# A change to a kernel

A Trainium2 kernel in Tile. Each change is traced through the code before it is run; then its result is given, and at the end why.

## The inputs

From the reference program:

~~~python
kernel_name = 'mk_conv_attn_hybrid_d2_conv_nchw128_f0ea8f'
~~~

The reference program's inputs, by name, type and shape:

~~~text
x: float32 [4, 128, 64, 64]
L0_conv_w_off: float32 [18, 128, 3, 3]
L0_conv_b_off: float32 [18]
L0_conv_w_mask: float32 [9, 128, 3, 3]
L0_conv_b_mask: float32 [9]
L0_conv_weight: float32 [128, 128, 3, 3]
L0_conv_bias: float32 [128]
L1_attn_rx_theta: float32 [8]
L1_attn_ry_theta: float32 [8]
L1_attn_w_comb: float32 [128, 128]
L1_attn_b_comb: float32 [128]
L1_attn_w1: float32 [512, 8]
L1_attn_b1: float32 [512]
L1_attn_w2: float32 [128, 512]
L1_attn_b2: float32 [128]
L1_attn_g1: float32 [128]
L1_attn_beta1: float32 [128]
L1_attn_g2: float32 [128]
L1_attn_beta2: float32 [128]
L1_ffn_router_w: float32 [128, 8]
L1_ffn_router_b: float32 [8]
L1_ffn_expert_w: float32 [8, 128, 128]
L1_ffn_expert_b: float32 [8, 128]
~~~

## The kernel

This version passes the check below. Parts that the changes do not touch are left out, as marked.

~~~python
import math
from contextlib import ExitStack
import concourse.bass as bass
import concourse.tile as tile
from concourse import mybir
from concourse.masks import make_identity
from concourse._compat import with_exitstack
F32 = mybir.dt.float32
I32 = mybir.dt.int32
F32R = mybir.dt.float32r
AF = mybir.ActivationFunctionType
ALU = mybir.AluOpType
AX = mybir.AxisListType
PE = mybir.EngineType.PE
DVE = mybir.EngineType.DVE
SP = mybir.EngineType.SP
POOL = mybir.EngineType.Pool
PSUM = bass.MemoryType.PSUM
DRAM = bass.MemoryType.DRAM
P = 128
C = 128
HH = 64
WW = 64
NPOS = HH * WW
NBLK = NPOS // P
CH = 512
NCH = NPOS // CH
KK = 9
HEADS = 16
HD = 8
NGRP = 4
FFN = 512
NE = 8
TW = WW + 3
LO = -2.0
HI = HH + 0.5
ROUND = 12582912.0
LAG = 2
LOTS = ([range(8)], [range(8)], [range(4), range(4, 8)], [[c] for c in range(8)])
NP2 = 7
NV = 3
NF2 = 11
NST = 3
NET = 2
NCU = 2
QW = HD + 1
QG = 4 * QW
QL = QG + 23
QR = HEADS * QW + 23
PI2_A = 6.28125
PI2_B = 2.0 * math.pi - PI2_A
SIN = (-0.1666666596354223, 0.00833324210801853, -0.00019822735835019672, 2.6347445557912756e-06)
class Beside:
    STEP = 1.82
    RATE = 0.44
    LATE = 0.50
    def __init__(self):
        self.now = self.credit = self.dve = self.pool = self.bank = 0.0
        self.lock = None
        self.rate = self.RATE
        self.fills = 1
        self.queue = []
        self.deferred = []
    def later(self, when, emit):
        self.deferred.append((when, emit))
    def flush(self, until=None):
        while self.deferred:
            due = min(self.deferred, key=lambda d: d[0])
            if until is not None and due[0] > until:
                return
            self.deferred.remove(due)
            due[1]()
    def add(self, name, gen, rank, first=False):
        job = dict(name=name, gen=gen, rank=rank, late=not first, ready=self.now, need=None)
        if self._next(job):
            self.queue.append(job)
            self._sort()
    def _sort(self):
        self.queue.sort(key=lambda j: (j["rank"], j["late"]))
    def _next(self, job):
        job["need"] = next(job["gen"], None)
        return job["need"] is not None
    def _run(self, job):
        pe, dve, lat, hold, _ = job["need"]
        end = self.now
        if pe:
            end = self.now + 0.45 + pe
            self.credit -= pe
        if dve:
            self.dve = max(self.dve, end + (0.2 if pe else 0.0)) + dve
            end = self.dve
        if pe and hold is not None:
            self.bank = end
            self.lock = job if hold else None
        job["ready"] = end + lat if lat >= 0.0 and (pe or lat) else self.now
        self.floor = 0.0
        if not self._next(job):
            self.queue.remove(job)
        job["ready"] = max(job["ready"], self.floor)
    def _fits(self, job, backlog):
        pe, dve, lat, hold, after = job["need"]
        if max(job["ready"], after) > self.now + 0.3:
            return False
        if (dve or not pe) and self.dve - self.now > backlog:
            return False
        return not pe or hold is None or not (
            self.lock not in (None, job) or (self.lock is None and self.bank > self.now + 0.4)
        )
    def step(self, backlog):
        self.now += self.STEP
        self.flush(self.now)
        self.credit = min(self.credit + self.rate, self.RATE)
        for fills, limit in ((False, min(0.8, backlog)), (True, backlog), (False, backlog)):
            for _ in range(self.fills if fills else 8):
                job = next(
                    (j for j in self.queue
                     if (j["need"][0] > 0) == fills and self._fits(j, limit)), None
                )
                if job is None or (
                    fills and self.fills == 1 and self.credit - job["need"][0] < -self.LATE
                ):
                    break
                self._run(job)
    def rank(self, name, rank):
        for j in self.queue:
            if j["name"] == name:
                j["rank"] = rank
        self._sort()
    def has(self, name):
        return any(j["name"] == name for j in self.queue)
    def force(self, name):
        def begin(job):
            pe, dve, lat, hold, after = job["need"]
            return max(self.now, job["ready"], after, self.dve - 2.0, self.bank if pe else 0.0)
        jobs = [j for j in self.queue if j["name"] == name]
        if self.lock in jobs:
            jobs = [j for j in jobs if j is self.lock or not j["need"][0]]
        elif self.lock is not None:
            jobs = [self.lock]
        job = min(jobs, key=begin)
        self.now = begin(job)
        self.credit = 0.0
        self.flush(self.now)
        self._run(job)
    def gathered(self):
        self.pool = max(self.pool, self.now + 0.3) + 3.9
        return self.pool + 2.8
    def powered(self):
        self.pool = max(self.pool, self.dve + 0.2) + 1.1
        self.floor = self.pool + 0.3
    def drain(self, name=None):
        while True:
            self.flush()
            left = [j for j in self.queue if name is None or j["name"] == name]
            if not left:
                return
            job = left[0] if left[0]["need"][3] is None else self.lock or left[0]
            self._run(job)
FREE = -1.0
def need(pe=0.0, dve=0.0, lat=0.0, hold=False, after=0.0):
    return pe, dve, lat, hold, after
def ve(n, ops=1):
    return ops * (0.17 + n / 960.0)
MM256 = 0.44
MM128 = 0.23
def tr(n):
    return 0.13 + 0.115 * n
@with_exitstack
def kernel_body(
    ctx: ExitStack,
    tc: tile.TileContext,
    x: bass.AP,
    wom: bass.AP,
    bom: bass.AP,
    wconv: bass.AP,
    bconv: bass.AP,
    rx: bass.AP,
    ry: bass.AP,
    wcomb: bass.AP,
    w1: bass.AP,
    b1: bass.AP,
    w2: bass.AP,
    vecs: bass.AP,
    rw: bass.AP,
    rb: bass.AP,
    ew: bass.AP,
    eb: bass.AP,
    grid: bass.AP,
    gmean: bass.AP,
    out: bass.AP,
):
    nc = tc.nc
    NB = x.shape[0]
    xf = x.rearrange("b c h w -> b c (h w)")
    of = out.rearrange("b c h w -> b c (h w)")
    cpool = ctx.enter_context(tc.tile_pool(name="const", bufs=1))
    big = ctx.enter_context(tc.tile_pool(name="big", bufs=1))
    work = ctx.enter_context(tc.tile_pool(name="work", bufs=2))
    dram = ctx.enter_context(tc.tile_pool(name="table", bufs=1, space=DRAM))
    ps_s = ctx.enter_context(tc.tile_pool(name="ps_s", bufs=3, space=PSUM))
    ps_a = ctx.enter_context(tc.tile_pool(name="ps_a", bufs=1, space=PSUM))
    ps_m = ctx.enter_context(tc.tile_pool(name="ps_m", bufs=1, space=PSUM))
    beside = Beside()
    prepared = {}
    progress = {}
    featuring = []
    summed = []
    alone = []
    def misc(name):
        if alone:
            return ps_s.tile([P, 2, 512], F32, tag="sc", name=name)[:, 0, :]
        return ps_m.tile([P, 512], F32, tag="misc", name=name)
    def by_columns(dst, lhsT, rhs, start, stop):
        for c in range(0, P, 32):
            nc.tensor.matmul(
                dst[c : c + 32], lhsT=lhsT[:, c : c + 32], rhs=rhs, start=start, stop=stop
            )
    ident = cpool.tile([P, P], F32, name="ident")
    make_identity(nc, ident)
    expo = cpool.tile([P, 4], F32, name="expo")
    nc.vector.memset(expo, -0.5)
    not_yet = []
    def fill(t, ap, late):
        def emit():
            nc.scalar.dma_start(out=t, in_=ap)
        if late:
            not_yet.append(emit)
        else:
            emit()
    def load(ap, shape, name, late=False):
        t = cpool.tile(shape, F32, name=name)
        fill(t, ap, late)
        return t
    def load_bc(ap, n, name, late=False):
        t = cpool.tile([P, n], F32, name=name)
        fill(t, ap.to_broadcast([P, n]), late)
        return t
    gm = load(gmean, [P, P], "gm")
    NTAB = 2
    tabs = [dram.tile([TW * TW + 1, 2 * C], F32, name=f"tab{i}") for i in range(NTAB)]
    def borders(tab, queue):
        zero = work.tile([P, 4, 4, P], F32, tag="st", name="zero", bufs=NST)
        zero = zero.rearrange("p r h x -> p r (h x)")[:TW, :2, : 2 * C]
        nc.gpsimd.memset(zero, 0.0)
        tv = tab[: TW * TW].rearrange("(y x) c -> y x c", x=TW)
        queue.dma_start(out=tab[TW * TW :], in_=zero[:1, 0])
        for s in (0, TW - 2):
            queue.dma_start(out=tv[s : s + 2].rearrange("y x c -> x y c"), in_=zero)
            queue.dma_start(out=tv[2 : TW - 2, s : s + 2, :], in_=zero[: TW - 4])
    borders(tabs[0], nc.scalar)
    wom_sb = cpool.tile([P, KK, 32], F32, name="wom_sb")
    nc.vector.memset(wom_sb, 0.0)
    nc.scalar.dma_start(out=wom_sb[:, :, :27], in_=wom)
    bom_sb = cpool.tile([P, 1], F32, name="bom_sb")
# ... lines 255 to 265 left out
    vec_sb = cpool.tile([P, 6, C], F32, name="vec_sb")
# ... lines 267 to 269 left out
    rw_sb = cpool.tile([P, 32], F32, name="rw_sb")
# ... lines 271 to 275 left out
    w1_4 = work.tile([32, FFN], F32, tag="f2", name="w1_4", bufs=NF2)
    for i in range(4):
        fill(w1_4[HD * i : HD * (i + 1), :], w1, True)
    is_lo = cpool.tile([32, 1], F32, name="is_lo")
    is_hi = cpool.tile([32, 1], F32, name="is_hi")
    pick = ident[:32, :32].rearrange("p (r l d) -> p l r d", l=2, d=HD)
    w1_h = work.tile([32, FFN], F32R, tag="f2", name="w1_h", bufs=NF2)
    w1_x = cpool.tile([32, FFN], F32R, name="w1_x")
    down = cpool.tile([P, NE], F32, name="down")
# ... lines 285 to 303 left out
    def rsqrt(dst, var, eps, n, tag):
        t = work.tile([P, n], F32, tag=tag, name=tag)
        nc.vector.tensor_scalar(t, var, eps, None, ALU.add)
        beside.later(
            beside.dve, lambda: nc.gpsimd.tensor_tensor(dst, t, expo[:, :n], ALU.pow)
        )
        beside.powered()
    cry = cpool.tile([P, HD], F32, name="cry")
    cry_n = cpool.tile([P, HD], F32, name="cry_n")
    cry_r = cpool.tile([P, HD], F32, name="cry_r")
    def settle():
        nc.vector.tensor_reduce(is_hi, pick[:, 0], AX.XY, ALU.add)
        nc.vector.tensor_reduce(is_lo, pick[:, 1], AX.XY, ALU.add)
        nc.vector.tensor_copy(w1_h, w1_4)
        nc.vector.tensor_tensor(w1_4, w1_4, w1_h.bitcast(F32), ALU.subtract)
        nc.vector.tensor_scalar(w1_h, w1_h.bitcast(F32), is_hi, None, ALU.mult)
        nc.vector.scalar_tensor_tensor(w1_x, w1_4, is_lo, w1_h.bitcast(F32), ALU.mult, ALU.add)
        for _ in cosine(cry, ry_sb, cry_n, cry_r, 0.0):
            pass
    NFX = 1
    fxs = []
    for i in range(NFX):
        t = big.tile([P, 4, QR], F32, name=f"fx{i}")
        nc.gpsimd.memset(t, 0.0)
        h = t[:, :, : HEADS * QW].rearrange("p j (h d) -> p j h d", d=QW)
        nc.gpsimd.memset(h[:, :, :, HD : HD + 1], 1.0)
        fxs.append((t, h))
    def parked(shape, name, n=2):
        return [
            [dram.tile(shape, F32, name=f"{name}{i}_{c}") for c in range(NCH)] for i in range(n)
        ]
    x2d = parked([P, 4, C], "x2d", NB)
    fqd = parked([NGRP, P, 4, QL], "fqd")
    kTd = parked([P * NGRP, CH], "kTd")
    qTd = parked([P * NGRP, CH], "qTd")
    xtd = parked([P, 4, C], "xtd", NB)
    rdd = parked([HEADS, HD, CH // HD], "rdd", NB)
    atd = parked([NGRP, P, CH], "atd", NB)
    partd = [[dram.tile([P, CH], F32, name=f"part{g}_{c}") for c in range(NCH)] for g in range(NGRP)]
    smd = [dram.tile([32, KK, 4, 4, P], F32, name=f"smd{i}") for i in range(2)]
    etd = {}
    def group_norm(b, xc, got):
        st = work.tile([P, 8, 6], F32, tag="gn_st", name=f"gn_st{b}")
# ... lines 347 to 350 left out
        mv = work.tile([P, 2], F32, tag="gn_mv", name=f"gn_mv{b}")
# ... lines 352 to 355 left out
        mg = work.tile([P, 1], F32, tag="gn_mg", name=f"gn_mg{b}")
        nc.vector.tensor_copy(mg, pm[:, 0:1])
        d = work.tile([P, 1], F32, tag="gn_d", name=f"gn_d{b}")
# ... lines 359 to 363 left out
        rs = work.tile([P, 1], F32, tag="gn_rs", name=f"gn_rs{b}")
        rsqrt(rs, pv[:, 0:1], 1e-5, 1, "gn_t")
        got.extend((mg, rs))
    def spare(name):
        t = work.tile([P, 4, 4, P], F32, tag="et", name=name, bufs=NET)
        return t.rearrange("p r h x -> p (r h x)")
    def corner_table(b, xc, mg, rs, tab):
        tv = tab[: TW * TW].rearrange("(y x) (k c) -> y x k c", x=TW, c=C)
        for ch in range(NBLK // 8):
# ... lines 373 to 377 left out
            else:
                tok = work.tile([P, 3, 4 * C], F32, tag="v", name=f"tok{b}_{ch}", bufs=NV)
# ... lines 380 to 391 left out
            def put(ch=ch, tok=tok):
                for par in range(2):
                    for k in range(2):
                        y0 = 16 * ch + par + 2 - k
                        queue = nc.scalar if b == 0 and par == 1 and ch < 3 else nc.sync
                        queue.dma_start(
                            out=tv[y0 : y0 + 15 : 2, 2 : 2 + WW, k].rearrange("y x c -> x y c"),
                            in_=tok[WW * par : WW * (par + 1)],
                        )
            beside.later(beside.dve, put)
    def offsets(b, xn, idx, wt, rest):
        xn3 = xn.rearrange("p (h w) -> p h w", w=WW)
        HB = NBLK // 2
        def temp(name, n, half):
            return work.tile([P, HB, n], F32, tag="p2", name=f"{name}{b}_{half}", bufs=NP2)
        def products(half, got):
# ... lines 408 to 425 left out
            oc = work.tile([P, 512], F32, tag="p2", name=f"oc{b}_{half}", bufs=NP2)
# ... lines 427 to 456 left out
            def of_axis(t, a):
                return t.rearrange("p j (k a) -> p j k a", a=2)[:, :, :, a]
# ... lines 459 to 478 left out
    def deform(b, tab, idx, wt, rest):
        units = [
            (ch, kg, j) for ch in range(NCH) for kg in range(3) for j in range(4 * ch, 4 * ch + 4)
        ]
        ahead = []
        issued = 0
        def early(n):
            return b == 0 and n < 3 * 12
        def gather(last):
            nonlocal issued
            while issued < len(units) and issued <= last + (4 if early(issued) else 2):
# ... lines 490 to 494 left out
                else:
                    v = work.tile([P, 3, 4 * C], F32, tag="v", name=f"v{b}_{j}_{kg}", bufs=NV)
# ... lines 497 to 506 left out
        for n, (ch, kg, j) in enumerate(units):
# ... lines 508 to 524 left out
            if b == 0 and ch < 2:
                if n % 12 == 0:
                    while len(summed) < ch:
                        yield need(lat=0.5)
                    sT = big.tile([P, KK, CH], F32, tag="xs", name=f"sT_first{ch}")
# ... lines 530 to 533 left out
                def move(sT=sT, kg=kg, i=j % 4, pt=pt):
                    nc.vector.tensor_copy(
                        sT[:, 3 * kg : 3 * kg + 3, P * i : P * (i + 1)],
                        pt[:, : 3 * P].rearrange("p (k c) -> p k c", c=P),
                    )
# ... lines 539 to 549 left out
            if j % 4 == 0:
                beside.flush(sent)
                tr9 = work.tile([P, 4, 4, 4, 32], F32, tag="st", name=f"tr{b}_{ch}_{kg}", bufs=NST)
# ... lines 553 to 562 left out
            def put(ch=ch, kg=kg, tr9=tr9):
                for o in range(4):
                    nc.sync.dma_start(
                        out=smd[ch % 2][:, 3 * kg : 3 * kg + 3, :, o].rearrange(
                            "i k c n -> i (k c) n"
                        ),
                        in_=tr9[32 * o : 32 * (o + 1), :3].rearrange("p k c j t -> p (k c) (j t)"),
                    )
# ... lines 571 to 582 left out
    def convolved(b, ch, sT=None):
        xr = work.tile([P, CH], F32, tag="p2", name=f"xr{b}_{ch}", bufs=NP2)
        nc.sync.dma_start(out=xr, in_=xf[b, :, CH * ch : CH * (ch + 1)])
        in_order = sT is not None
        if not in_order:
            yield need(lat=2.5)
            sT = big.tile([P, KK, CH], F32, tag="xs", name=f"sT{b}_{ch}")
        def get(kg):
            for c in range(4):
                nc.sync.dma_start(
                    out=sT[32 * c : 32 * (c + 1), 3 * kg : 3 * kg + 3],
                    in_=smd[ch % 2][:, 3 * kg : 3 * kg + 3, c].rearrange("i k o n -> i k (o n)"),
                )
# ... lines 596 to 625 left out
        x2 = work.tile([P, 4, C], F32, tag="p2", name=f"x2_{b}_{ch}", bufs=NP2)
        nc.vector.tensor_copy(x2, pt.rearrange("p (i c) -> p i c", c=C))
        beside.later(beside.dve, lambda: nc.sync.dma_start(out=x2d[b][ch], in_=x2))
        mean = work.tile([P, 4], F32, tag="lt_m", name=f"mean{b}_{ch}")
        rstd = work.tile([P, 4], F32, tag="lt_r", name=f"rstd{b}_{ch}")
        yield from features(b, ch, x2, mean, rstd)
    def layer_norm_stats(src, mean, rstd, tag):
        mv = work.tile([P, 4, 2], F32, tag=f"{tag}_mv", name=f"{tag}_mv")
        for i in range(4):
            if i % 2 == 0:
                yield need(dve=2 * (ve(128) + 0.15))
            st = work.tile([P, 6], F32, tag=f"{tag}_st", name=f"{tag}_st", bufs=4)
            nc.vector.bn_stats(st, src[:, i, :])
            nc.vector.bn_aggr(mv[:, i, :], st)
        yield need(dve=0.2, lat=0.2)
        nc.vector.tensor_copy(mean, mv[:, :, 0])
        rsqrt(rstd, mv[:, :, 1], 1e-5, 4, f"{tag}_t")
    def normalized(dst, src, mean, rstd):
        for i in range(4):
            nc.vector.tensor_scalar(
                dst[:, i, :], src[:, i, :], mean[:, i : i + 1], rstd[:, i : i + 1],
                ALU.subtract, ALU.mult,
            )
    def features(b, ch, x2, mean, rstd):
        yield from layer_norm_stats(x2, mean, rstd, "lt")
        def temp(name, shape=(P, 4 * C), dt=F32):
            return work.tile(list(shape), dt, tag="p2", name=f"{name}{b}_{ch}", bufs=NP2)
# ... lines 653 to 676 left out
        def put_values():
            for g in range(NGRP):
                nc.sync.dma_start(out=fqd[b % 2][ch][g], in_=fx[:, :, QG * g : QG * g + QL])
        beside.later(beside.dve + 2.0, put_values)
        yield need(pe=tr(4), dve=ve(512, 2))
# ... lines 682 to 687 left out
        def put(part, fT):
            kd = kTd[b % 2][ch].rearrange("(h l r d) n -> l r h d n", l=2, r=2, d=HD)
            qd = qTd[b % 2][ch].rearrange("(h r l d) n -> l r h d n", l=2, r=2, d=HD)
            for rep in range(2):
                nc.sync.dma_start(out=kd[part, rep], in_=fT)
                nc.sync.dma_start(out=qd[part, rep], in_=fT)
# ... lines 694 to 697 left out
    def prepare(b):
        xs = big.tile([P, KK, CH], F32, tag="xs", name=f"xc{b}")
# ... lines 700 to 713 left out
        idx = work.tile([P, NBLK, KK], I32, tag="idx", name=f"idx{b}", bufs=1)
        wt = work.tile([P, NBLK, KK, 4], F32, tag="wt", name=f"wt{b}", bufs=1)
# ... lines 716 to 720 left out
    def bc4(v):
        return v[:, None, :].to_broadcast([P, 4, C])
    def temp2(name, shape=(P, 4, C)):
        return work.tile(list(shape), F32, tag="f2", name=name, bufs=NF2)
    def transposed(src, tag, got):
        yield need(pe=tr(4), dve=ve(512), lat=0.2)
        pt = misc(f"{tag}_ps")
        for i in range(4):
            nc.tensor.transpose(pt[:, P * i : P * (i + 1)], src[:, i, :], ident)
        t = temp2(f"{tag}T", (P, 512))
        nc.vector.tensor_copy(t, pt)
        got.append(t)
    def attention_out(b, ch, r, aT, a4):
# ... lines 734 to 746 left out
        m = work.tile([P, 4], F32, tag="ln_m", name=f"m1{b}_{ch}")
        rs = work.tile([P, 4], F32, tag="ln_r", name=f"r1{b}_{ch}")
# ... lines 749 to 754 left out
    def feed_forward(b, ch, x4, a4):
        z3 = [
            work.tile([P, 4, HD], F32, tag=f"zf{k}", name=f"zf{k}{b}_{ch}") for k in range(3)
# ... lines 758 to 762 left out
        zx = work.tile([P, 4, 4, HD], F32, tag="zx", name=f"zx{b}_{ch}")
# ... lines 764 to 774 left out
        zT = work.tile([32, 512], F32R, tag="f2", name=f"zT{b}_{ch}", bufs=NF2)
# ... lines 776 to 790 left out
                    yield need(pe=2 * MM128, dve=ve(512) if last else 0.0, lat=0.0 if last else FREE, hold=not last)
                if i == 0 and f == 0:
                    pf = misc(f"f_ps{b}_{ch}")
                by_columns(
                    pf[:, C * i : C * (i + 1)], hT[f][:, P * i : P * (i + 1)], w2_sb[:, f, :],
                    f == 0, f == FFN // P - 1,
                )
        nc.vector.tensor_tensor(a4, a4, pf.rearrange("p (i c) -> p i c", c=C), ALU.add)
        m = work.tile([P, 4], F32, tag="ln_m", name=f"m2{b}_{ch}")
        rs = work.tile([P, 4], F32, tag="ln_r", name=f"r2{b}_{ch}")
        yield from layer_norm_stats(a4, m, rs, "ln")
        yield need(dve=ve(128, 4))
        normalized(a4, a4, m, rs)
        yield need(dve=ve(512, 2))
        nc.vector.tensor_tensor(a4, a4, bc4(g2), ALU.mult)
        nc.vector.tensor_tensor(a4, a4, bc4(beta2), ALU.add)
        yield need(dve=ve(512))
        nc.vector.tensor_tensor(x4, x4, a4, ALU.add)
    def experts(b, ch, x4):
        m = work.tile([P, 4], F32, tag="ln_m", name=f"m3{b}_{ch}")
        rs = work.tile([P, 4], F32, tag="ln_r", name=f"r3{b}_{ch}")
        yield from layer_norm_stats(x4, m, rs, "ln")
        yield need(dve=ve(128, 4), lat=0.2)
        u = temp2(f"u{b}_{ch}")
        normalized(u, x4, m, rs)
        got = []
        yield from transposed(u, f"u{b}_{ch}", got)
        uT = got.pop()
        def small(name, n=NE):
            return work.tile([P, 4, n] if n > 1 else [P, 4], F32, tag=name, name=f"{name}{b}_{ch}")
        def bcx(t):
            return t[:, :, None].to_broadcast([P, 4, NE])
        lg, ex, eq, gt = small("lg"), small("ex"), small("eq"), small("gt")
        mx, sm = small("mx", 1), small("sm", 1)
        down4 = down[:, None, :].to_broadcast([P, 4, NE])
        yield need(pe=MM128, dve=ve(128), lat=0.2)
        pl = misc(f"l_ps{b}_{ch}")
        for i in range(4):
            nc.tensor.matmul(
                pl[32 * i : 32 * (i + 1), :P], lhsT=rw_sb, rhs=uT[:, P * i : P * (i + 1)],
                start=True, stop=True,
            )
        lT = work.tile([P, P], F32, tag="lT", name=f"lT{b}_{ch}")
        nc.vector.tensor_copy(lT, pl[:, :P])
        yield need(pe=tr(1), dve=ve(32, 3), lat=2.0)
        pt = misc(f"lt_ps{b}_{ch}")
        nc.tensor.transpose(pt[:, :P], lT, ident)
        nc.vector.tensor_tensor(
            lg, pt[:, :P].rearrange("p (i e) -> p i e", e=32)[:, :, :NE],
            rb_sb[:, None, :].to_broadcast([P, 4, NE]), ALU.add,
        )
        nc.vector.tensor_reduce(mx, lg, AX.X, ALU.max)
        nc.vector.tensor_tensor(lg, lg, bcx(mx), ALU.subtract)
        nc.scalar.activation(ex, lg, AF.Exp)
        for rnd in range(2):
            yield need(dve=ve(32, 7), lat=0.2)
            nc.vector.tensor_reduce(mx, ex, AX.X, ALU.max)
            nc.vector.tensor_tensor(eq, ex, bcx(mx), ALU.is_equal)
            nc.vector.tensor_tensor(eq, eq, down4, ALU.mult)
            nc.vector.tensor_reduce(sm, eq, AX.X, ALU.max)
            nc.vector.tensor_tensor(eq, bcx(sm), down4, ALU.is_equal)
            if rnd == 0:
                nc.vector.tensor_tensor(gt, ex, eq, ALU.mult)
                nc.vector.scalar_tensor_tensor(ex, eq, -2.0, ex, ALU.mult, ALU.add)
            else:
                nc.vector.tensor_tensor(lg, ex, eq, ALU.mult)
                nc.vector.tensor_tensor(gt, gt, lg, ALU.add)
        yield need(dve=ve(32, 3), lat=0.2)
        nc.vector.tensor_reduce(sm, gt, AX.X, ALU.add)
        nc.vector.reciprocal(sm, sm)
        nc.vector.tensor_tensor(gt, gt, bcx(sm), ALU.mult)
        yield need(pe=tr(4), dve=ve(512), lat=0.2)
        pg = misc(f"g_ps{b}_{ch}")
        for i in range(4):
            nc.tensor.transpose(pg[:NE, P * i : P * (i + 1)], gt[:, i, :], ident)
        gT = temp2(f"gT{b}_{ch}", (NE, 512))
        nc.vector.tensor_copy(gT, pg[:NE, :])
        for i in range(4):
            if i % 2 == 0:
                yield need(pe=2 * MM128, dve=ve(512) if i else 0.0, lat=FREE, hold=not i)
            if i == 0:
                pb = misc(f"eb_ps{b}_{ch}")
            nc.tensor.matmul(
                pb[:, C * i : C * (i + 1)], lhsT=gT[:, P * i : P * (i + 1)], rhs=eb_sb,
                start=True, stop=True,
            )
        nc.vector.tensor_tensor(x4, x4, pb.rearrange("p (i c) -> p i c", c=C), ALU.add)
        for i in range(4):
            ws = [temp2(f"eo{b}_{ch}_{i}_{hf}") for hf in range(2)]
            for hf in range(2):
                for part in range(2):
                    yield need(pe=MM256, dve=ve(512) if part else 0.0, lat=FREE, hold=not part)
                    if part == 0:
                        pe = misc(f"e_ps{b}_{ch}_{i}_{hf}")
                    e0 = 4 * hf + 2 * part
                    by_columns(
                        pe[:, 256 * part : 256 * (part + 1)], uT[:, P * i : P * (i + 1)],
                        ew_sb[:, e0 : e0 + 2, :].rearrange("p e c -> p (e c)"), True, True,
                    )
                nc.vector.tensor_tensor(
                    ws[hf], pe.rearrange("p (e c) -> p e c", c=C),
                    gt[:, i, 4 * hf : 4 * (hf + 1), None].to_broadcast([P, 4, C]), ALU.mult,
                )
            yield need(dve=ve(512))
            w = ws[0]
            nc.vector.tensor_tensor(w, w, ws[1], ALU.add)
            yield need(dve=ve(256) + ve(128, 2), lat=0.2)
            nc.vector.tensor_tensor(w[:, :2, :], w[:, :2, :], w[:, 2:4, :], ALU.add)
            nc.vector.tensor_tensor(w[:, 0, :], w[:, 0, :], w[:, 1, :], ALU.add)
            nc.vector.tensor_tensor(x4[:, i, :], x4[:, i, :], w[:, 0, :], ALU.add)
        got = []
        yield from transposed(x4, f"y{b}_{ch}", got)
        y = got.pop()
        beside.later(
            beside.dve,
            lambda: nc.sync.dma_start(out=of[b, :, CH * ch : CH * (ch + 1)], in_=y),
        )
    def finish(b, ch):
        x4 = temp2(f"x4_{b}_{ch}")
        nc.sync.dma_start(out=x4, in_=x2d[b][ch])
        rows = atd[b][ch].rearrange("g (h d) n -> (g h) d n", d=32)
        aT = temp2(f"aT{b}_{ch}", (P, CH))
        nc.sync.dma_start(out=aT, in_=rows[:, :HD])
        rd = work.tile([P, CH // HD], F32, tag="rd", name=f"rd{b}_{ch}")
        nc.sync.dma_start(out=rd, in_=rows[:, HD].rearrange("h (q n) -> h q n", q=HD))
        r = temp2(f"r{b}_{ch}")
        nc.sync.dma_start(out=r, in_=xtd[b][ch])
        yield need(lat=4.0)
        yield need(dve=0.6, lat=0.1)
        nc.vector.reciprocal(rd, rd)
        yield need(lat=3.5)
        nc.sync.dma_start(out=rdd[b][ch].rearrange("h q n -> (h q) n"), in_=rd)
        yield need(lat=6.0)
        a4 = temp2(f"a4_{b}_{ch}")
        nc.sync.dma_start(
            out=a4.rearrange("p i c -> p (i c)"),
            in_=rdd[b][ch].rearrange("h q n -> h (q n)")[:, None, :].to_broadcast([HEADS, HD, CH]),
        )
        yield from attention_out(b, ch, r, aT, a4)
        yield from feed_forward(b, ch, x4, a4)
        yield from experts(b, ch, x4)
    def park_context(b, g, sc, cu):
        def put():
            nc.sync.dma_start(out=atd[b][sc][g], in_=cu)
            groups[b, sc] = groups.get((b, sc), 0) + 1
            if groups[b, sc] == NGRP:
                done.append((b, sc))
                if len(active) < 2:
                    beside.add("finish", finishing(), 1 + len(active))
        beside.later(beside.dve, put)
    def park_sums(g, sc, cu):
        def put():
            nc.sync.dma_start(out=partd[g][sc], in_=cu)
            storing.discard((g, sc))
        storing.add((g, sc))
        beside.later(beside.dve, put)
    def turn(es, run, t):
        b, g, sc = runs[run][:3]
        st = work.tile([P, 4, 4, P], F32, tag="st", name=f"st{run}_{t}", bufs=NST)
        beside.dve = max(beside.dve, beside.now + 0.9)
        for pr in range(2):
            nc.vector.transpose(
                out=st[:, :, 2 * pr : 2 * pr + 2, :].rearrange("p o h (q j) -> p o (h q) j", j=32),
                in_=es[pr].rearrange("p h (q o i) -> p o (h q) i", o=4, i=32),
            )
            beside.dve += ve(1024)
        slot = etd_slot(g, sc, t)
        def put():
            nc.sync.dma_start(
                out=slot.rearrange("p o x -> p (o x)"), in_=st.rearrange("p o h x -> p (o h x)")
            )
            turning.discard((g, sc, t))
        turning.add((g, sc, t))
        beside.later(beside.dve, put)
    def etd_slot(g, sc, t):
        key = g, t // 4 % 3, t // 4 - sc, t % 4
        if key not in etd:
            etd[key] = dram.tile([P, 4, 4 * P], F32, name="etd" + "_".join(map(str, key)))
        return etd[key]
    room = [NET]
    asking = []
    def granted(emit):
        if room[0]:
            room[0] -= 1
            emit()
        else:
            asking.append(emit)
    def returned():
        if asking:
            asking.pop(0)()
        else:
            room[0] += 1
    def fetch_values(run):
        b, g, _ = runs[run][:3]
        for giver in takes[run]:
            q = work.tile([P, 4, QL], F32, tag="qv", name=f"qv{run}_{giver}", bufs=2)
            nc.sync.dma_start(
                out=q.rearrange("p t x -> p (t x)"),
                in_=fqd[b % 2][giver][g].rearrange("(o i) t x -> i o (t x)", o=4),
            )
            values[run, giver] = q
    def fetch(run, giver, kt):
        _, g, sc = runs[run][:3]
        t = 4 * sc + kt
        if (g, giver, t) in turning:
            beside.flush()
        e = work.tile([P, 4, 4, P], F32, tag="et", name=f"et{run}_{giver}_{kt}", bufs=NET)
        nc.sync.dma_start(
            out=e.rearrange("p r h x -> p r (h x)"),
            in_=etd_slot(g, giver, t).rearrange("(r i) o x -> i o r x", i=32),
        )
        fetched[run, giver, kt] = e, beside.now + 16.0
    def from_turned(run, acc):
        for giver in takes[run]:
            qv = values.pop((run, giver)).rearrange("p t x -> p (t x)")
            for kt in range(4):
                while (run, giver, kt) not in fetched:
                    yield need(lat=1.0)
                e, landed = fetched.pop((run, giver, kt))
                for half in range(2):
                    yield need(pe=MM256, hold=None, after=landed)
                    for t in (2 * half, 2 * half + 1):
                        for h in range(4):
                            at = QL * t + QW * h
                            nc.tensor.matmul(
                                acc[32 * h : 32 * (h + 1), P * kt : P * (kt + 1)],
                                lhsT=qv[:, at : at + 32],
                                rhs=e[:, :, h, 32 * t : 32 * (t + 1)],
                                start=False, stop=False,
                            )
                returned()
    keys, queries, values = {}, {}, {}
    turning, storing = set(), set()
    landing = {}
    fetched = {}
    groups, done, active = {}, [], []
    def finishing():
        active.append(True)
        while done:
            yield from finish(*done.pop(0))
        active.pop()
    def load_keys(key, slot):
        b, g, c = key
        k = work.tile([P, CH], F32R, tag=f"kT{slot}", name=f"kT{b}_{g}_{c}", bufs=1)
        nc.sync.dma_start(out=k.bitcast(F32), in_=kTd[b % 2][c][P * g : P * (g + 1)])
        q = work.tile([P, 4, QL], F32, tag=f"qf{slot}", name=f"qf{b}_{g}_{c}", bufs=1)
        nc.sync.dma_start(out=q, in_=fqd[b % 2][c][g])
        keys[key] = (k, q)
        landing[key] = beside.now + 8.0
    def load_queries(run):
        b, g, sc = runs[run][:3]
        if run not in queries and (b, sc) in prepared:
            q = work.tile([P, CH], F32R, tag="qT", name=f"qT{run}", bufs=3)
            nc.sync.dma_start(out=q.bitcast(F32), in_=qTd[b % 2][sc][P * g : P * (g + 1)])
            queries[run] = q
            landing[run] = beside.now + 4.0
    def scores(run, t):
        b, g = runs[run][:2]
        ps = [
            ps_s.tile([P, 2, 512], F32, tag="sc", name=f"sc{run}_{t}_{pr}") for pr in range(2)
        ]
        kT, qT = keys[b, g, t // 4][0], queries[run]
        for i in range(4):
            h = 32 * i
            nc.tensor.matmul(
                ps[i // 2][:, i % 2, :],
                lhsT=kT[h : h + 32, P * (t % 4) : P * (t % 4 + 1)],
                rhs=qT[h : h + 32, :],
                start=True, stop=True,
            )
        es = []
        for pr in range(2):
            e = work.tile([P, 2, 512], F32, tag="e", name=f"e{run}_{t}_{pr}", bufs=6)
            nc.scalar.activation(e, ps[pr], AF.Exp, scale=1.0 / math.sqrt(HD))
            es.append(e)
        return es
    def context(acc, run, t, es):
        b, g, _, ts, _ = runs[run]
        qf = keys[b, g, t // 4][1]
        for h in range(4):
            nc.tensor.matmul(
                acc[32 * h : 32 * (h + 1), :],
                lhsT=qf[:, t % 4, QW * h : QW * h + 32],
                rhs=es[h // 2][:, h % 2, :],
                start=(t == ts[0]), stop=(t == ts[-1]),
            )
    WHOLE, FIRST, MORE, LAST = range(4)
    runs = []
    gives, takes = set(), {}
    def gifts(b, g, sc):
        first = (4 if g == NGRP - 1 else 3) if b == 0 else 0
        return [sc + 1] if first <= sc < NCH - 1 else []
    def add_run(b, g, sc, chunks, kind):
        takes[len(runs)] = [i for i in range(sc) if sc in gifts(b, g, i)] if kind == WHOLE else []
        given = [4 * c + i for c in gifts(b, g, sc) for i in range(4)] if kind in (WHOLE, LAST) else []
        ts = [
            4 * c + i for c in chunks for i in range(4)
            if c not in takes[len(runs)] and 4 * c + i not in given
        ]
        length = len(ts) + len(given)
        for k, t in enumerate(given):
            ts.insert((k + 1) * length // (len(given) + 1), t)
            gives.add((len(runs), t))
        runs.append((b, g, sc, ts, kind))
    def extend(g, had, new, kind):
        for sc in had:
            add_run(0, g, sc, new, kind)
        for sc in new:
            add_run(0, g, sc, [*had, *new], FIRST)
    for c in range(2):
        for g in range(NGRP):
            extend(g, range(c), [c], MORE)
    for c in range(2, 4):
        for g in range(2):
            extend(g, range(c), [c], MORE)
    opening = len(runs)
    for g in range(2, NGRP):
        extend(g, range(2), [2, 3], MORE)
    for sc in range(4):
        add_run(0, NGRP - 1, sc, [4, 5], MORE)
    for g in (3, 0, 1, 2):
        for sc in range(4):
            add_run(0, g, sc, range(6 if g == 3 else 4, 8), LAST)
        for sc in range(4, 8):
            add_run(0, g, sc, range(NCH), WHOLE)
    for b in range(1, NB):
        for part in LOTS[b]:
            for g in range(NGRP):
                for sc in part:
                    add_run(b, g, sc, range(NCH), WHOLE)
    steps = [(run, t) for run, r in enumerate(runs) for t in r[3]]
    ends = [0]
    for r in runs:
        ends.append(ends[-1] + len(r[3]))
    of_batch = {runs[i][0]: ends[i + 1] for i in range(len(runs))}
    touched = {}
    for n, (run, t) in enumerate(steps):
        b, g, sc = runs[run][:3]
        touched.setdefault((b, g, t // 4), []).append(n)
    loads, held = [], {}
    for n, key in sorted((n, k) for k, ns in touched.items() for n in ns):
        if key in held.values():
            continue
        if len(held) < NCH:
            slot, after = len(held), -1
        else:
            def idle(slot):
                ns = touched[held[slot]]
                coming = [m for m in ns if m >= n]
                return (-min(coming[0] - n, 60) if coming else -60), max(m for m in ns if m < n)
            slot = min(held, key=idle)
            after = idle(slot)[1]
        held[slot] = key
        loads.append((key, slot, after, n))
    def load_next(n, wanted=()):
        for load in loads[:8]:
            key, slot, after, _ = load
            if key[:1] + key[2:] not in prepared or prepared[key[0], key[2]] > beside.now:
                continue
            if any(l[1] == slot for l in loads[: loads.index(load)]):
                continue
            if n > after + (0 if key in wanted else 1):
                loads.remove(load)
                load_keys(key, slot)
    def at_hand(step, n):
        run, t = steps[step]
        b, g, sc = runs[run][:3]
        wanted = [(b, g, t // 4)]
        def missing():
            return any(l[0] in wanted and l[3] <= step for l in loads)
        if missing():
            load_next(n, wanted)
        load_queries(run)
        if missing() or run not in queries:
            return False
        early = b == 0 and run < opening + 40
        return not early or max([landing[run]] + [landing[k] for k in wanted]) <= beside.now
    es = []
    n = issued = begun = 0
    beside.rate = 1.0
    with tc.manual_schedule(engines={PE, DVE, SP, POOL}):
        alone.append(True)
        beside.add("prepare", prepare(0), 2)
        while (0, 0) not in prepared:
            beside.force("prepare")
        beside.flush()
        alone.clear()
        while n < len(steps):
            if issued < len(steps) and issued <= n + LAG and at_hand(issued, n):
                es.append(scores(*steps[issued]))
                issued += 1
            elif issued <= n:
                if beside.has("prepare"):
                    beside.force("prepare")
                else:
                    beside.now += beside.STEP
                    beside.flush(beside.now)
                continue
            run, t = steps[n]
            b, g, sc, ts, kind = runs[run]
            following = runs[run + 1] if run + 1 < len(runs) else None
            at = n - ends[run]
            streaming = run < opening
            for m in (n, n + 1):
                if m < issued and steps[m] in gives:
                    gives.remove(steps[m])
                    turn(es[m - n], *steps[m])
            beside.fills = 3 if run < 12 else 1
            if streaming:
                backlog = 1.5
            else:
                backlog = 0.4 if at >= len(ts) - 3 else 3.2
            if b + 1 < NB:
                share = (n - begun) / (of_batch[b] - 80 - begun)
                beside.rank("prepare", 2 if progress.get(b + 1, 0.0) > share else 0.5)
            beside.step(backlog)
            if issued <= n + LAG and issued < len(steps) and at_hand(issued, n):
                continue
            load_next(n)
            if t == ts[0]:
                if kind in (MORE, LAST):
                    if (g, sc) in storing:
                        beside.flush()
                    cu = work.tile([P, 512], F32, tag="cu", name=f"cu{run}", bufs=NCU)
                    nc.sync.dma_start(out=cu, in_=partd[g][sc])
                if run == opening:
                    beside.rate = beside.RATE
                acc = ps_a.tile([P, 512], F32, tag="acc", name=f"acc{run}")
                if not beside.has("prepare") and b + 1 < NB and (b + 1, 0) not in prepared:
                    beside.rate = beside.RATE
                    begun = n
                    beside.add("prepare", prepare(b + 1), 2)
            if at == len(ts) - 1:
                beside.drain("turned")
            if following:
                if following[0] != b and at == 0:
                    beside.drain("prepare")
                if at == 1:
                    load_queries(run + 1)
                    if len(ts) <= 8 and run + 2 < len(runs):
                        load_queries(run + 2)
                if takes[run + 1] and at == len(ts) - 5:
                    fetch_values(run + 1)
                    for giver in takes[run + 1]:
                        for kt in range(4):
                            granted(lambda a=(run + 1, giver, kt): fetch(*a))
            context(acc, run, t, es.pop(0))
            n += 1
            if at == 0 and takes[run]:
                beside.add("turned", from_turned(run, acc), -1)
            if at < len(ts) - 1:
                continue
            beside.dve = max(beside.dve, beside.now + 1.9) + ve(512)
            if kind in (WHOLE, FIRST):
                cu = work.tile([P, 512], F32, tag="cu", name=f"cu{run}", bufs=NCU)
                nc.vector.tensor_copy(cu, acc)
            else:
                nc.vector.tensor_tensor(cu, cu, acc, ALU.add)
            if kind in (WHOLE, LAST):
                park_context(b, g, sc, cu)
            else:
                park_sums(g, sc, cu)
        alone.append(True)
        beside.drain()
def host_layout(i):
    import numpy as np
    def a(name):
        return np.asarray(i[name])
    def taps(w):
        return w.transpose(1, 2, 3, 0).reshape(C, KK, -1)
    def row(name):
        return a(name).reshape(1, -1)
    pos = np.arange(NPOS)
    tap = np.arange(KK)
    gy = (pos // WW - 1)[:, None] + (tap // 3)[None, :]
    gx = (pos % WW - 1)[:, None] + (tap % 3)[None, :]
    grid = np.stack([gy, gx], -1).reshape(NBLK, P, 18).transpose(1, 0, 2).astype(np.float32)
    ch = np.arange(C)
    gmean = (0.25 * (ch[:, None] // 4 == ch[None, :] // 4)).astype(np.float32)
    v = {
        "x": a("x"),
        "wom": np.concatenate([taps(a("L0_conv_w_off")), taps(a("L0_conv_w_mask"))], axis=2),
        "bom": np.concatenate([row("L0_conv_b_off"), row("L0_conv_b_mask")], axis=1).T,
        "wconv": taps(a("L0_conv_weight")),
        "bconv": row("L0_conv_bias"),
        "rx": row("L1_attn_rx_theta"),
        "ry": row("L1_attn_ry_theta"),
# ... lines 1278 to 1296 left out
def kernel(**inputs):
# ... lines 1298 to 1303 left out
    for name, t in host_layout(inputs).items():
        arrays[f"in_{name}_dram"] = t
        args.append(
            nc.dram_tensor(
# ... lines 1308 to 1311 left out
    args.append(nc.dram_tensor("out_0_dram", shape, F32, kind="ExternalOutput").ap())
# ... lines 1313 to 1317 left out
~~~

## The check

Each version is built for the chip and then run in the instruction-level simulator with its race detector on. The run must end, and the outputs must be finite and agree with the reference within bounds. A version can fail by a data race, a semaphore race, a deadlock, NaN or inf, wrong values, a read of memory that it has not written, or a refusal by the build. The simulator fills memory that was never written with NaN and refuses most reads of bytes that still belong to an earlier tile. Tile gives a tile its slot at its first write; tiles of one tag take their slots in the order in which the code first writes them, while other ready work may be reordered; a deadlock over slots is found when the kernel is built. The race detector takes semaphore waits and drains, with what follows from them, as order. Queue order serves between TensorE's matmuls and transposes, except in the row-tile case below; on another engine it does not order a compute instruction's write after an earlier compute instruction's read, whatever the distance. It also counts as data races, when nothing orders them, two engines on one PSUM bank and 32-partition quadrant, reads included; two matmuls from different row tiles of one tiling mode into one bank and quadrant; and two Pool instructions in which different Q7 cores both read or both write the same 16 partitions, the cores being counted from each operand's start partition. A wait on an engine's compute instruction covers its earlier compute instructions. Most reads of SBUF or PSUM bytes last written under another tensor's name are refused, padding included.

## Change 1, to the kernel above

~~~diff
--- before.py
+++ after.py
@@ -42,17 +42,18 @@
 NF2 = 11
 NST = 3
 NET = 2
+NQV = 4
 NCU = 2
 QW = HD + 1
 QG = 4 * QW
-QL = QG + 23
-QR = HEADS * QW + 23
+QL = QG
+QR = HEADS * QW
 PI2_A = 6.28125
 PI2_B = 2.0 * math.pi - PI2_A
 SIN = (-0.1666666596354223, 0.00833324210801853, -0.00019822735835019672, 2.6347445557912756e-06)
 class Beside:
     STEP = 1.82
-    RATE = 0.44
+    RATE = 0.5
     LATE = 0.50
     def __init__(self):
         self.now = self.credit = self.dve = self.pool = self.bank = 0.0
@@ -983,7 +984,7 @@
     def fetch_values(run):
         b, g, _ = runs[run][:3]
         for giver in takes[run]:
-            q = work.tile([P, 4, QL], F32, tag="qv", name=f"qv{run}_{giver}", bufs=2)
+            q = work.tile([P, 4, QG], F32, tag="qv", name=f"qv{run}_{giver}", bufs=NQV)
             nc.sync.dma_start(
                 out=q.rearrange("p t x -> p (t x)"),
                 in_=fqd[b % 2][giver][g].rearrange("(o i) t x -> i o (t x)", o=4),
@@ -1011,10 +1012,10 @@
                     yield need(pe=MM256, hold=None, after=landed)
                     for t in (2 * half, 2 * half + 1):
                         for h in range(4):
-                            at = QL * t + QW * h
+                            at = QG * t + QW * h
                             nc.tensor.matmul(
-                                acc[32 * h : 32 * (h + 1), P * kt : P * (kt + 1)],
-                                lhsT=qv[:, at : at + 32],
+                                acc[32 * h : 32 * h + QW, P * kt : P * (kt + 1)],
+                                lhsT=qv[:, at : at + QW],
                                 rhs=e[:, :, h, 32 * t : 32 * (t + 1)],
                                 start=False, stop=False,
                             )
@@ -1067,10 +1068,13 @@
     def context(acc, run, t, es):
         b, g, _, ts, _ = runs[run]
         qf = keys[b, g, t // 4][1]
+        flat = qf.rearrange("p t x -> p (t x)")
+        width = 32 if t == ts[0] else QW
         for h in range(4):
+            first = QG * (t % 4) + QW * h
             nc.tensor.matmul(
-                acc[32 * h : 32 * (h + 1), :],
-                lhsT=qf[:, t % 4, QW * h : QW * h + 32],
+                acc[32 * h : 32 * h + width, :],
+                lhsT=flat[:, first : first + width],
                 rhs=es[h // 2][:, h % 2, :],
                 start=(t == ts[0]), stop=(t == ts[-1]),
             )
@@ -1079,7 +1083,9 @@
     gives, takes = set(), {}
     def gifts(b, g, sc):
         first = (4 if g == NGRP - 1 else 3) if b == 0 else 0
-        return [sc + 1] if first <= sc < NCH - 1 else []
+        if not first <= sc < NCH - 1:
+            return []
+        return [sc + 1, sc + 2] if b > 0 and sc % 2 == 0 and sc < NCH - 2 else [sc + 1]
     def add_run(b, g, sc, chunks, kind):
         takes[len(runs)] = [i for i in range(sc) if sc in gifts(b, g, i)] if kind == WHOLE else []
         given = [4 * c + i for c in gifts(b, g, sc) for i in range(4)] if kind in (WHOLE, LAST) else []
~~~

### Trace

1. The hunks, in order.
 - Constants: `NQV = 4`. `QL` goes from 59 to 36 and `QR` from 167 to 144, which resizes `fx`, `fqd`, `qf` and `qv`. `RATE` becomes 0.5.
 - `fetch_values`: `qv` is `[P, 4, QG]` with 4 bufs.
 - `from_turned`: stride `QG`, weights 9 wide, 9 output rows per quadrant of `acc`.
 - `context`: a flat view of `qf`, width 32 at `ts[0]` and 9 later.
 - `gifts`: for b > 0 and even sc < 6, also `sc + 2`. This touches `takes`, `gives`, `ts`, `etd`, and the `st` and `et` tags.

2. Shapes after the padding goes. `put_values` reads `fx[:, :, QG * g : QG * g + QL]`. The last group gives 108:144, and `fx` is 144 wide, so it fits exactly. `h` covers `HEADS * QW` = 144, which `fx` gets from a memset to 0 and then ones in column `HD`. `fqd` is `[4, P, 4, 36]`, and both readers (`load_keys` and `fetch_values`) use 36. The lines of `features` that fill `fx` are partly left out; the printed `h` view sets their extent.

3. Does the wide first read run past `qf`? `flat` has 144 elements. With width 32, `first` = 36·(t%4) + 9h. At t%4 = 3 and h = 3 it would end at 167, so everything depends on `ts[0] % 4`. For b = 0 the runs start at chunk boundaries: 0, 4, 8, 16, 24. The LAST run with g < 3 and sc = 3 has gift [4] and chunks 4..7. Its bare list starts at 20, and the first insert goes to 16//5 = 3, so `ts[0]` = 20. For b > 0, insertion indices start at 32//9 = 3, 24//9 = 2 or 28//5 = 5, never 0. `ts[0]` is therefore the start of the first chunk neither taken nor given, always a multiple of 4. The widest read ends at 27 + 32 = 59. Narrow reads end at 108 + 27 + 9 = 144.

4. Are rows 9..31 of each `acc` quadrant defined when `nc.vector.tensor_copy(cu, acc)` reads all 128? The first context matmul covers 32 rows × 512 columns with `start=True`, once per h, so all 128 rows are written. Its extra weight columns come from the next head, or for h = 3 from the next t's block. All are finite, written by the `load_keys` DMA under `qf`'s own name. `finish` uses only `rows[:, :HD]` and `rows[:, HD]`, so rows 9..31 are discarded.

5. PSUM bits. The first matmul of each h clears and sets its own quadrant of the bank; later ones write rows 32h..32h+8 with no start. The Trainium skill's PSUM page gives `has_written` per quadrant × column, and under a per-element reading rows 0..8 were set as well. Both readings accumulate. `from_turned` is added only after `context` at `at == 0`, so it never precedes the start. The closing `stop` covers only 9 rows; the PSUM page says `last_mm` has no observable effect and that a synchronised partial read is allowed. Whether the builder objects to rows that never saw a stop is not shown.

6. Legality of nine columns: the outputs start at 0, 32, 64 and 96, which are quadrant starts. K stays 128, so there is one row tile and no pair of row tiles shares the bank. `lhsT` is fp32 `[128, 9]`, and the rhs free size is 512 or 4·32 = 128. These are legal by the Trainium skill's TensorE page.

7. Who gives and who takes, for b > 0?
 - gifts: 0→[1,2], 1→[2], 2→[3,4], 3→[4], 4→[5,6], 5→[6], 6→[7], 7→[].
 - takes: 1:[0], 2:[0,1], 3:[2], 4:[2,3], 5:[4], 6:[4,5], 7:[6].
 - Taken chunks leave `ts`, and `from_turned` loops over every giver and four kt. Each (query, key) pair is computed exactly once: run 2 has chunks 2..7 in `ts` and 0,1 turned.

 `scores` on the giver side uses the same symmetric exponent as before, now at distance 2; the transposes in `turn` do not depend on the distance.

8. Can an `etd` slot be overwritten before it is fetched? The key is `g, t//4 % 3, t//4 - sc, t % 4`. Distance 2 gives residues 2, 1, 0 for targets 2, 4, 6, all distinct. Distance 1 repeats every three targets: (1,1) serves targets 1, 4 and 7. Giver 3 writes for target 4 in a run later than run 1, whose fetches all finished by `beside.drain("turned")`. `LOTS` splits the parts, but for each g the order of sc among the runs that give or take stays ascending in all batches, and g is in the key. The next batch reuses a slot after target 5, 6 or 7 is consumed, or, at distance 2, after 2, 4, 6.

9. Is a tile turned before it is fetched? Fetching of run+1 begins at `at == len(ts) - 5`.
 - Run 0: length 32, 8 gifts at 3, 7, 10, 14, 17, 21, 24, 28. The fetch at 27 is for target 1, whose tiles lie at ≤ 14. The tile at 28 belongs to target 2, a later run.
 - Run 1: length 28, gifts at 5, 11, 16, 22, fetch at 23.
 - Run 2: length 24, gifts at 2, 5, 8, 10, 13, 16, 18, 21; target 3's lie at ≤ 10, fetch at 19.
 - Run 6: length 24, last gift at 19, fetch at 19. The `for m in (n, n + 1)` loop runs earlier in the same iteration, and `fetch` flushes when the key is in `turning`.

 Every put is emitted ahead of its fetch.

10. `et` slots: NET = 2, and a run can now ask for 8 fetches. `granted` emits two and queues the rest; `returned()` comes after the matmuls of each tile and releases the next. The queue is FIFO, so the current run's fetches precede those of run+1, and `drain("turned")` always finds one being granted. Each slot's earlier reader is already emitted on PE. No cycle.

11. `qv` slots: fetched at len−5 while the current run's are live. The worst case is batch 3, where sc = 2 follows sc = 2 of another g: 2 + 2 = 4 tiles, equal to `NQV`. The tiles displaced are those of the run before, consumed by the drain. With the old value of 2 this would have stuck; with 4 it closes.

12. `st` slots, NST = 3, shared with `tr9`. Gifts are now as close as 2 steps (8 and 10). A turn raises `beside.dve` by 2·1.24 = 2.47, and `step` flushes every 1.82. With a backlog of 3.2, turn 8's put is due at about T+5.7 and turn 10's at about T+8.1; turn 13 comes at about T+9.1. Hence at most two puts are pending beside one `tr9`, which makes three. A late put would still depend only on work emitted before it, the DVE transposes among it. The lines around `tr9`'s put are partly left out, so this margin is not proven to the last step.

13. Keys and space. `loads` is rebuilt from `steps`; a load's `after` is below its own step, so `at_hand` succeeds by n = step. In bytes per partition: `qv` 1888 → 2304, eight `qf` −2944, `fx` −368, so SBUF use falls. `RATE` and the shorter batches only move the prepare work, and `beside.drain("prepare")` still bounds it.

14. Weighing. No certain fault was found. The riskiest new access is the full read of `acc` after 9-row matmuls, closed by `width = 32 if t == ts[0] else QW`. Remaining doubts are `st` slot pressure against the SP order, and a builder check on unstopped rows. The forecast is a pass.

Verdict before the run: it passes the check (chance of passing: 80 in 100).

### Result

The version deadlocked.

~~~text
DeadlockException: Deadlock detected!
Tile h0_7_2_43258 (needed by I-43259, InstTensorScalarPtr from kernel.py::784) is waiting for a slot of tag 'f2' of pool 'work' (bufs=11); all of that tag's slots are held by a4_0_6_39021, a4_0_7_41485, h0_6_0_42395, h0_6_1_42440, h0_6_2_42623, h0_7_0_42663, h0_7_1_42822, x4_0_6_38324, x4_0_7_41283, zT0_6_40939, zT0_7_42601.
Tile h_ps0_7_3_43274 (needed by I-43275, InstMatmult from kernel.py::782) is waiting for a slot of tag 'misc' of pool 'ps_m' (bufs=1); all of that tag's slots are held by h_ps0_7_2_43256.
If the tiles on a line above must be live at the same time, raise bufs= for their tag or give some of them another tag.
  line 1319, in kernel: with _tile.TileContext(nc) as tc:
~~~

## Trying a fix

The second pair of lines follows from the first: `h_ps0_7_2_43256` keeps the one `misc` bank because its reader, I-43259, cannot write `h0_7_2_43258`. The root is tag `f2`. Two `finishing()` jobs stand in `feed_forward` together, for (0, 6) and (0, 7). Each holds up to six of `x4`, `a4`, `zT` and the four `h` tiles at once, 12 against `NF2 = 11`. The code writes `h0_7_2` before `h0_6_3`; the eleven holders, 3 + 4 + 3 + 1 up to `zT0_6`, are all still read by later code. The interleaving comes from `Beside`, which counts no `f2` slots. Most likely `RATE = 0.5` moved it; the new gifts also move `beside.dve`. A repair must keep two jobs out of `feed_forward` at once, in `drain` too. An exclusive turn is taken, plus one slot.

~~~diff
--- before.py
+++ after.py
@@ -40,5 +40,5 @@
 NP2 = 7
 NV = 3
-NF2 = 11
+NF2 = 12
 NST = 3
 NET = 2
@@ -59,4 +59,5 @@
         self.now = self.credit = self.dve = self.pool = self.bank = 0.0
         self.lock = None
+        self.current = self.feeder = None
         self.rate = self.RATE
         self.fills = 1
@@ -80,4 +81,5 @@
         self.queue.sort(key=lambda j: (j["rank"], j["late"]))
     def _next(self, job):
+        self.current = job
         job["need"] = next(job["gen"], None)
         return job["need"] is not None
@@ -156,5 +158,6 @@
             if not left:
                 return
-            job = left[0] if left[0]["need"][3] is None else self.lock or left[0]
+            head = self.feeder if self.feeder in left else left[0]
+            job = head if head["need"][3] is None else self.lock or head
             self._run(job)
 FREE = -1.0
@@ -929,5 +932,9 @@
         )
         yield from attention_out(b, ch, r, aT, a4)
+        while beside.feeder is not None:
+            yield need(lat=1.0)
+        beside.feeder = beside.current
         yield from feed_forward(b, ch, x4, a4)
+        beside.feeder = None
         yield from experts(b, ch, x4)
     def park_context(b, g, sc, cu):
~~~

One job at a time holds up to six of the seven `f2` tiles of `feed_forward`; the other, loading or in `experts`, holds about four or five, within 12. The added slot costs 2048 bytes, below the 2896 freed. `drain` prefers the feeder, so a waiting job at the head of the queue cannot spin for ever. Remaining risks are the left-out lines of `attention_out`, the shifted order of later work, `st` pressure from the denser gifts, and a second fault in batches not yet reached. Chance of passing: 70 in 100.

The patched version passed the check.

The run confirms that gate and slot together pass the check; it was not run on a chip. It tested neither hunk alone. The patch cures the fault, giving up the overlap of two `feed_forward` jobs.

"3 + 4 + 3 + 1" is a false split: the holders are 6 of (0, 6) and 5 of (0, 7). "A repair must keep two jobs out" is too strong: enough slots would also do. "four or five" partly guesses at the left-out `attention_out`.

## Why change 1 failed

A tile keeps its slot until its readers are done, and tiles of one tag are first written in the order of the code. So a job may be overtaken only while the tiles of both jobs that are live at once fit in `bufs`. `Beside` orders the finish jobs by modelled time, rank and credit, and before the patch knew nothing of `f2` slots; `tc.manual_schedule` then fixes that order for PE, DVE, SP and POOL.

Before the change, with `RATE = 0.44` and the old gifts, the order stayed within the slots; nothing in the code forbade this one. After `opening`, `beside.rate` takes `RATE`, and `step` spends it on the fills of every job, so `RATE = 0.5` is the likely trigger. `gifts` is unchanged for b = 0, but late chunks of batch 0 may be finished beside turns of batch 1, so the new gifts are not ruled out. No run isolates either.

On a chip. The build stops while the instructions are being ordered, so no program exists and nothing reaches a chip.

The trace in hindsight. Step 13 is wrong: "`RATE` and the shorter batches only move the prepare work". `step` applies `self.credit` to every queued job with a fill, the two `finish` jobs included. Steps 10 to 12 counted `et`, `qv` and `st`, but no step counted `f2`, although `temp2` and `zT` show `bufs=NF2`. Three lists are incomplete, without harm. Step 3 leaves out the start 12, of the MORE runs that take chunk 3, and the first insert of sc = 6 for b > 0, 24//5 = 4. Step 4 names only h = 3, but the 32 columns of h = 1 and h = 2 also run past column 36 into the next t's block.

The printed lines were enough to suspect that risk, though the lines that make the `h` tiles are left out and only the message shows that they are of tag `f2`. `finishing` also takes a new chunk under its old rank, so a later chunk may overtake an earlier one. That this order would be reached needed a replay of `Beside`.

Step 14 listed only `st` pressure and unstopped rows; neither appeared in the result, and the patched version, which leaves the lines of both as they were, passed.

To carry over. When a change can move the order that a hand-made schedule model gives, by a constant such as `RATE` or by the work it counts, count for each shared tag the live tiles of all jobs that may interleave, against `bufs`. The old order may be all that kept the total within it.
